# A change to a kernel

A Trainium2 kernel in raw Bass. Each change is traced through the code before it is run; then its result is given, and at the end why.

## The inputs

From the reference program:

~~~python
kernel_name = 'mk_vit_tower_d1_tok_img768_r4_87a2d4'
~~~

The reference program's inputs, by name, type and shape:

~~~text
x: float32 [16, 3, 96, 96]
L0_tok_proj_w: float32 [192, 768]
L0_tok_proj_b: float32 [192]
L0_tok_cls_token: float32 [1, 1, 192]
L0_tok_pos_embedding: float32 [1, 37, 192]
L0_attn_W_qkv: float32 [192, 576]
L0_attn_W_proj: float32 [192, 192]
L0_attn_b_proj: float32 [192]
L0_attn_gamma: float32 [192]
L0_attn_beta: float32 [192]
L0_attn_random_features: float32 [64, 16]
L0_ffn_router_w: float32 [8, 192]
L0_ffn_w1: float32 [8, 192, 768]
L0_ffn_w2: float32 [8, 768, 192]
~~~

## The kernel

This version passes the check below. Parts that the changes do not touch are left out, as marked.

~~~python
from contextlib import ExitStack
import numpy as np
import concourse.bass as bass
from concourse import mybir
from concourse.alu_op_type import AluOpType as ALU
ACT = mybir.ActivationFunctionType
AX = mybir.AxisListType
F32 = mybir.dt.float32
F32R = mybir.dt.float32r
B, C, IMG, PATCH = 16, 3, 96, 16
NP = (IMG // PATCH) ** 2
N = NP + 1
TOK = B * N
HALF = TOK // 2
D = 192
DR = D - 128
KC = PATCH * PATCH * C // 128
T = -(-TOK // 128)
TP = 128 * T
LAST = TOK - 128 * (T - 1)
H, DH, M = 12, 16, 64
PAIRS = H // 2
HG = 4
NG = H // HG
IT = 3
S = -(-B // IT)
VW = DH + 1
E, F = 8, 768
FC = F // 128
WB = 2 * 128 + D
LN_EPS = 1e-5
DEN_EPS = 1e-6
QKV = NG * 128 + D
A_QK, A_V, A_RF, A_MASK = 0, NG * 128, QKV, QKV + HG * M
A_END = A_MASK + 4
B_P, B_R, B_GAM, B_BET, B_TRI = 0, D, D + E, 2 * D + E, 3 * D + E
B_END = B_TRI + E * E
R_QK, R_V, R_P, R_R = 0, NG * 128, NG * 128 + D, NG * 128 + 2 * D
R_END = R_R + E
def vit_tower(nc, xT, embed_w, pos_w, ident_w, att_a, att_b, att_r, expert_w, out):
    ctx = ExitStack()
    with ctx:
        def sb(name, shape, dt=F32):
            return ctx.enter_context(nc.sbuf_tensor(name, shape, dt))
        def psum(name, shape):
            return ctx.enter_context(nc.psum_tensor(name, shape, F32))
        def sem(name):
            return ctx.enter_context(nc.semaphore(name))
        tokP = psum("tokP", [128, 2, 512])
        turnP = psum("turnP", [128, 2, 512])
        featP = psum("featP", [128, 2, 2, 512])
        ident = sb("ident", [128, 128])
        wa = sb("wa", [128, A_END])
        wb = sb("wb", [128, B_END])
        wr = sb("wr", [DR + 1, R_END])
# ... lines 56 to 88 left out
        def early_sb(name, shape, dt=F32):
            return attention.enter_context(nc.sbuf_tensor(name, shape, dt))
        with ExitStack() as embedding:
            x_sb = embedding.enter_context(nc.sbuf_tensor("x_sb", [128, T, KC * 128], F32))
            embed_sb = embedding.enter_context(nc.sbuf_tensor("embed_sb", [128, KC, D], F32))
            pos_sb = embedding.enter_context(nc.sbuf_tensor("pos_sb", [N + 2, D + TP], F32))
        qp = early_sb("qp", [128, PAIRS, TOK])
        qa = early_sb("qa", [128, NG, TOK])
        ka = early_sb("ka", [128, NG, TOK])
# ... lines 98 to 101 left out
        w_in_h = early_sb("w_in_h", [128, 2, QKV], F32R)
        w_in_l = early_sb("w_in_l", [128, 2, QKV], F32R)
# ... lines 104 to 113 left out
        wa_landed = sem("wa_landed")
        wb_landed = sem("wb_landed")
        wr_landed = sem("wr_landed")
# ... lines 117 to 129 left out
        hb_ready = sem("hb_ready")
        xn_ready = sem("xn_ready")
        turned = sem("turned")
        win_high = sem("win_high")
        win_split = sem("win_split")
        xT_high = sem("xT_high")
        xT_split = sem("xT_split")
        x2_ready = sem("x2_ready")
        qk_done = sem("qk_done")
        q_copied = sem("q_copied")
        k_copied = sem("k_copied")
        q_ready = sem("q_ready")
        k_ready = sem("k_ready")
        v_done = sem("v_done")
        vm_ready = sem("vm_ready")
        kproj_done = sem("kproj_done")
        qproj_done = sem("qproj_done")
        kp_ready = sem("kp_ready")
        qp_ready = sem("qp_ready")
        kv_done = sem("kv_done")
        kv_low = sem("kv_low")
        kv_high = sem("kv_high")
        att_done = sem("att_done")
        bank_cleared = sem("bank_cleared")
        nmr_ready = sem("nmr_ready")
        xn2_ready = sem("xn2_ready")
# ... lines 156 to 163 left out
        hid_ready = sem("hid_ready")
        down_done = sem("down_done")
        summed = sem("summed")
        res_ready = sem("res_ready")
        dve_step = sem("dve_step")
        def y_tile(t):
            return featP[:, t // 2, t % 2, 0:D] if t < 4 else tokP[:, 1, 0:D]
        block = ctx.enter_context(nc.Block())
        @block.sync
        def _(sp):
            for half in range(2):
                c, w = KC * 128 // 2, KC * D // 2
                sp.dma_start(embed_sb[:].rearrange("p c d -> p (c d)")[:, w * half:w * (half + 1)],
                             embed_w[:, w * half:w * (half + 1)]).then_inc(embed_landed[half], 16)
                sp.dma_start(x_sb[:, 0, c * half:c * (half + 1)], xT[0][:, c * half:c * (half + 1)]).then_inc(first_landed[half], 16)
            sp.dma_start(pos_sb[:], pos_w).then_inc(pos_landed, 16)
            sp.dma_start(x_sb[:, 1, :], xT[1]).then_inc(x_landed[1], 16)
            sp.dma_start(ident[:], ident_w).then_inc(ident_landed, 16)
            sp.dma_start(x_sb[:, 2, :], xT[2]).then_inc(x_landed[2], 16)
            sp.dma_start(x_sb[:, 3, :], xT[3]).then_inc(x_landed[3], 16)
            sp.dma_start(wr[:], att_r).then_inc(wr_landed, 16)
            sp.dma_start(x_sb[:, 4, :], xT[4]).then_inc(x_landed[4], 16)
            sp.dma_start(wa[:], att_a).then_inc(wa_landed, 16)
            sp.dma_start(wb[:], att_b).then_inc(wb_landed, 16)
            for k in range(2):
                sp.dma_start(w_raw[:, k].rearrange("p c w -> p (c w)"), expert_w[k]).then_inc(w_landed[k], 16)
            def load(k, u):
                sp.wait_ge(w_split, (k - 1) * FC)
                src = expert_w[k] if isinstance(k, int) else expert_w[bass.ds(k, 1)].rearrange("k p w -> (k p) w")
                sp.dma_start(w_raw[:, u].rearrange("p c w -> p (c w)"), src).then_inc(w_landed[u], 16)
            sp.wait_ge(w_split, 2 * FC)
            with sp.Fori(1, E // 2) as i:
                load(i * 2, 0)
                load(i * 2 + 1, 1)
            load(E, 0)
            for t in range(T):
                n = 128 if t < T - 1 else LAST
                sp.wait_ge(res_ready, t + 1)
                sp.dma_start(out[128 * t:128 * t + n, :], res[0:n, t, :]).then_inc(out_stored, 16)
            sp.wait_ge(out_stored, 16 * T)
        @block.gpsimd
        def _(pool):
            nc.gpsimd.memset(mhalf[:], -0.5).then_inc(pool_const, 1)
            nc.gpsimd.memset(kv[:], 0.0).then_inc(pool_const, 1)
            nc.gpsimd.memset(oTa[:, TOK:TP], 0.0).then_inc(pool_const, 1)
            nc.gpsimd.memset(oTb[0:DR, TOK:TP], 0.0).then_inc(pool_const, 1)
            pool.wait_ge(pool_const, 4)
            nc.gpsimd.memset(oTb[DR:DR + 1, :], 1.0).then_inc(pool_const, 1)
            pool.wait_ge(pool_const, 5)
            def inverse_root(norm, t):
                pool.wait_ge(ve_ready[norm], t + 1)
                nc.gpsimd.tensor_tensor(rstd[:, norm, t:t + 1], ve[:, norm, t:t + 1], mhalf[:], ALU.pow).then_inc(rstd_ready[norm], 1)
            for t in range(T):
                inverse_root(0, t)
            pool.wait_ge(wb_landed, 16)
            for t in range(T):
                nc.gpsimd.tensor_tensor(hb[:, t, :], h[:, t, :], wb[:, B_BET:B_BET + D], ALU.add).then_inc(hb_ready, 1)
            for t in range(T + 1):
                if t < T:
                    inverse_root(1, t)
                if t >= 1:
                    inverse_root(2, t - 1)
        @block.scalar
        def _(act):
            for t in range(T + 1):
                if t < T:
                    act.wait_ge(embed_done, t + 1)
                    nc.scalar.copy(h[:, t, :], tokP[:, t % 2, 0:D]).then_inc(h_ready, 1)
                if t >= 1:
                    act.wait_ge(turned, t)
                    c = slice(128 * (t - 1), 128 * t)
                    nc.scalar.copy(xh[:, 0, c], turnP[:, (t - 1) % 2, 0:128]).then_inc(xT_high, 1)
                    nc.scalar.copy(xh[0:DR, 1, c], turnP[0:DR, (t - 1) % 2, 128:256]).then_inc(xT_high, 1)
                if t == 2:
                    act.wait_ge(wr_landed, 16)
                    for at in (0, DR):
                        nc.scalar.copy(w_in_h[at:at + DR, 1, :], wr[0:DR, R_QK:R_QK + QKV]).then_inc(win_high, 1)
                if t == 3:
                    act.wait_ge(wa_landed, 16)
                    nc.scalar.copy(w_in_h[:, 0, :], wa[:, A_QK:A_QK + QKV]).then_inc(win_high, 1)
            for i in range(2 * NG):
                n, g = i // NG, i % NG
                c = slice(HALF * n, HALF * (n + 1))
                act.wait_ge(qk_done, i + 1)
                nc.scalar.copy(ka[0:64, g, c], featP[64:128, (i // 2) % 2, i % 2, 0:HALF]).then_inc(k_copied, 1)
                act.wait_ge(k_copied, i + 1)
                nc.scalar.activation(ka[64:128, g, c], ka[0:64, g, c], ACT.Square).then_inc(k_ready, 1)
            def kv_rows_high(s):
                n = min(IT, B - IT * s)
                act.wait_ge(kv_done, s + 1)
                nc.scalar.activation(
                    kv[64:128, IT * s:IT * s + n, :, VW:2 * VW].rearrange("p i h v -> p h i v"),
                    turnP[64:128].rearrange("p b (h c) -> p (b h) c", c=128)[:, 0:PAIRS, 0:2 * VW * n].rearrange("p h (i v) -> p h i v", i=n)[:, :, :, VW:2 * VW],
                    ACT.Copy, scale=1.0 / M).then_inc(kv_high, 1)
            def high(k, u, j, cols=slice(0, WB)):
                nc.scalar.copy(wh[:, u, j, cols], w_raw[:, u, j, cols]).then_inc(w_high, 1)
            act.wait_ge(pool_const, 5)
            act.wait_ge(w_landed[0], 16)
            act.wait_ge(w_landed[1], 16)
            for s in range(S):
                rows = min(IT, B - IT * s) * N
                act.wait_ge(kproj_done, s + 1)
                if s >= 2:
                    act.wait_ge(kv_done, s - 1)
                nc.scalar.activation(kp[0:rows, s % 2, :], featP[0:rows, 0].rearrange("p b c -> p (b c)")[:, 0:H * M], ACT.Exp).then_inc(kp_ready, 1)
                act.wait_ge(qproj_done, s + 1)
                nc.scalar.activation(qp[:, s, :].rearrange("p (n t) -> p n t", n=2), featP[:, 1, :, 0:HALF], ACT.Exp).then_inc(qp_ready, 1)
                if s >= 1:
                    kv_rows_high(s - 1)
                high(0, 0, s, slice(0, 256))
                high(1, 1, s)
            kv_rows_high(S - 1)
            def take_oT(k):
                act.wait_ge(o_turned, k + 1)
                c = slice(4 * N * k, 4 * N * (k + 1))
                for dst, at, rows in ((oTa, 0, 128), (oTb, 256, DR)):
                    nc.scalar.copy(dst[0:rows, c].rearrange("p (i n) -> p i n", n=N),
                                   turnP[0:rows, k % 2, at:at + 256].rearrange("p (i n) -> p i n", n=64)[:, :, 0:N]).then_inc(oT_ready, 1)
            for k in range(4):
                take_oT(k)
            for t in range(T + 1):
                if t < T:
                    act.wait_ge(nmr_ready, t + 1)
                    nc.scalar.activation(xn2[:, t, 0:D], res[:, t, :], ACT.Identity, bias=nmr[:, t:t + 1],
                                         scale=rstd[:, 2, t:t + 1]).then_inc(xn2_ready, 1)
                    nc.scalar.activation(xn2[:, t, D:256], res[:, t, 128:D], ACT.Identity, bias=nmr[:, t:t + 1],
                                         scale=rstd[:, 2, t:t + 1]).then_inc(xn2_ready, 1)
                if t >= 1:
                    act.wait_ge(turned, T + t)
                    c = slice(128 * (t - 1), 128 * t)
                    src = turnP[:, (t - 1) % 2, 0:256].rearrange("p (h n) -> p h n", h=2)
                    nc.scalar.copy(xh[:, :, c], src).then_inc(x2_high, 1)
                    nc.scalar.copy(x2[:, :, c], src).then_inc(x2_ready, 1)
            act.wait_ge(lg_ready, 1)
            nc.scalar.activation(pe_[:], lg[:], ACT.Exp).then_inc(pexp_ready, 1)
            def gelu(e, u, j, first=False):
                act.wait_ge(up_done, e * FC + j + 1)
                src = featP[:, j % 2, :, 0:HALF]
                nc.scalar.activation(hh[:, u, j, 0:TOK].rearrange("p (n t) -> p n t", n=2), src, ACT.Gelu_apprx_tanh)
                if not (first and j < 2):
                    act.wait_ge(hid_split, e * FC + j - 1)
                nc.scalar.activation(act_full[:, j % 2, :].rearrange("p (n t) -> p n t", n=2), src,
                                     ACT.Gelu_apprx_tanh).then_inc(hid_ready, 1)
            def stage(e, u, first=False):
                act.wait_ge(w_landed[u], (e - u) * 8 + 32)
                act.wait_ge(up_done if first else down_done, FC if first else e * T)
                for j in range(FC):
                    high(e + 2, u, j)
                    gelu(e + 1, 1 - u, j)
# ... lines 313 to 319 left out
        def _(pe):
            def keep_clock(n, bank=0):
                for _ in range(n):
                    pe.matmul(tokP[:, bank, 256:384], spare[:], spare[:], start=True, stop=True)
            pe.wait_ge(spare_ready, 1)
            keep_clock(8)
            def turn(t):
                pe.wait_ge(xn_ready, t + 1)
                if t >= 2:
                    pe.wait_ge(xT_split, 2 * (t - 1))
                pe.transpose(turnP[:, t % 2, 0:128], xn1[:, t, 0:128], ident[:])
                pe.transpose(turnP[0:DR, t % 2, 128:256], xn1[:, t, 128:D], ident[:]).then_inc(turned, 1)
            for t in range(T):
                if t < T:
# ... lines 334 to 342 left out
                    if t == 0:
                        pe.wait_ge(pos_landed, 16)
                    pe.matmul(tokP[:, t % 2, 0:D], pos_sb[:, D + 128 * t:D + 128 * (t + 1)], pos_sb[:, 0:D], start=False, stop=True).then_inc(embed_done, 1)
                if t == 2:
                    pe.wait_ge(ident_landed, 16)
                if t >= 2:
                    turn(t - 2)
            def values(s):
                rows = min(IT, B - IT * s) * N
                c = slice(IT * N * s, IT * N * s + rows)
                v = slice(NG * 128, QKV)
                if s >= 2:
                    pe.wait_ge(vm_ready, s - 1)
                terms = [(xh[:, 0, c], w_in_h[:, 0, v]), (xh[:, 0, c], w_in_l[:, 0, v]), (xl[:, c], w_in_h[:, 0, v]),
                         (xh[:, 1, c], w_in_h[:, 1, v]),
                         (xh[0:DR, 1, c], w_in_l[0:DR, 1, v])]
                for k, (x, weights) in enumerate(terms):
                    mm = pe.matmul(tokP[0:rows, s % 2, 0:D], x, weights, start=(k == 0), stop=(k == len(terms) - 1))
                mm.then_inc(v_done, 1)
            pe.wait_ge(win_split, 2)
            pe.wait_ge(win_high, 3)
            pe.wait_ge(xT_split, 4)
            pe.wait_ge(h_ready, T)
            values(0)
            values(1)
            for i in range(2 * NG):
                n, g = i // NG, i % NG
                if i in (1, 2):
                    turn(T - 3 + i)
                pe.wait_ge(xT_split, 2 * (3 if n == 0 else T))
                if i >= 4:
                    pe.wait_ge(q_copied, i - 3)
                    pe.wait_ge(k_copied, i - 3)
                c = slice(HALF * n, HALF * (n + 1))
                bank = featP[:, (i // 2) % 2, i % 2, 0:HALF]
                w = slice(128 * g, 128 * (g + 1))
                terms = [(w_in_h[:, 0, w], xh[:, 0, c]), (w_in_h[:, 0, w], xl[:, c]), (w_in_l[:, 0, w], xh[:, 0, c]),
                         (w_in_h[:, 1, w], xh[:, 1, c]), (w_in_l[0:DR, 1, w], xh[0:DR, 1, c])]
                for k, (weights, x) in enumerate(terms):
                    mm = pe.matmul(bank, weights, x, start=(k == 0), stop=(k == len(terms) - 1))
                mm.then_inc(qk_done, 1)
            def key_sums(s):
                n = min(IT, B - IT * s)
                pe.wait_ge(kp_ready, s + 1)
                pe.wait_ge(vm_ready, s + 1)
                if s >= 1:
                    pe.wait_ge(kv_low, s)
                    pe.wait_ge(kv_high, s)
                for p in range(PAIRS):
                    mm = pe.matmul(turnP[:, p // 4, 128 * (p % 4):128 * (p % 4) + 2 * VW * n].rearrange("p (i v) -> p i v", i=n),
                                   kp[0:n * N, s % 2, 128 * p:128 * (p + 1)],
                                   vm[0:n * N, s % 2, 0:n, 2 * p:2 * p + 2, :].rearrange("p i h v -> p i (h v)"), start=True, stop=True)
                mm.then_inc(kv_done, 1)
            for s in range(S):
                rows = min(IT, B - IT * s) * N
                c = slice(IT * N * s, IT * N * s + rows)
                if s == 0:
                    pe.wait_ge(k_ready, 2 * NG)
                    pe.wait_ge(q_ready, 2 * NG)
                else:
                    pe.wait_ge(kp_ready, s)
                for g in range(NG):
                    mm = pe.matmul(featP[0:rows, 0, g // 2, 256 * (g % 2):256 * (g % 2) + HG * M], ka[:, g, c], wa[:, A_RF:A_RF + HG * M], start=True, stop=True)
                mm.then_inc(kproj_done, 1)
                if s >= 1:
                    pe.wait_ge(qp_ready, s)
                for n in range(2):
                    mm = pe.matmul(featP[:, 1, n, 0:HALF], wa[:, A_RF + 128 * (s % 2):A_RF + 128 * (s % 2 + 1)],
                                   qa[:, s // 2, HALF * n:HALF * (n + 1)], start=True, stop=True)
                mm.then_inc(qproj_done, 1)
                if s >= 1:
                    key_sums(s - 1)
                if s + 2 < S:
                    values(s + 2)
            key_sums(S - 1)
            pe.wait_ge(qp_ready, S)
            pe.wait_ge(kv_low, S)
            pe.wait_ge(kv_high, S)
            pe.wait_ge(bank_cleared, 1)
            def router(t):
                pe.wait_ge(x2_ready, t + 1)
                c = slice(128 * t, 128 * (t + 1))
                logits = tokP[:, 0, E * t:E * (t + 1)]
                pe.matmul(logits, x2[:, 0, c], wb[:, B_R:B_R + E], start=True, stop=False)
                pe.matmul(logits, x2[0:DR, 1, c], wr[0:DR, R_R:R_R + E], start=False, stop=True).then_inc(router_done, 1)
            def project(t):
                if t == 0:
                    pe.wait_ge(wb_landed, 16)
                if t == T - 1:
                    pe.wait_ge(vm_ready, S)
                pe.wait_ge(oT_ready, 2 * (-(-min(128 * (t + 1), TOK) // (4 * N))))
                c = slice(128 * t, 128 * (t + 1))
                y = y_tile(t)
                pe.matmul(y, ident[:], xn1[:, t, :], start=True, stop=False)
                pe.matmul(y, oTa[:, c], wb[:, B_P:B_P + D], start=False, stop=False)
                pe.matmul(y, oTb[:, c], wr[:, R_P:R_P + D], start=False, stop=True).then_inc(y_done, 1)
            def turn_o(k):
                pe.wait_ge(o_ready, k + 1)
                if k >= 2:
                    pe.wait_ge(oT_ready, 2 * (k - 1))
                for gg in range(2):
                    f = o[:, k, H * gg:H * (gg + 1), :].rearrange("p h d -> p (h d)")
                    pe.transpose(turnP[:, k % 2, 128 * gg:128 * (gg + 1)], f[:, 0:128], ident[:])
                    mm = pe.transpose(turnP[0:DR, k % 2, 256 + 128 * gg:256 + 128 * (gg + 1)], f[:, 128:D], ident[:])
                mm.then_inc(o_turned, 1)
            for k in range(4):
                for gg in range(2):
                    for half in range(2):
                        b = 4 * k + 2 * gg + half
                        for p in range(PAIRS):
                            at = 2 * VW * (PAIRS * gg + p)
                            mm = pe.matmul(featP[64 * half:64 * half + N, k // 2, k % 2, at:at + 2 * VW],
                                           qp[:, p, N * b:N * (b + 1)], kv[:, b, p, :], start=True, stop=True)
                mm.then_inc(att_done, 1)
                if k >= 1:
                    turn_o(k - 1)
                if k >= 2:
                    project(k - 2)
            turn_o(3)
            for t in range(2, T):
                project(t)
# ... lines 464 to 473 left out
            def up(e, u, j, first=False, halves=(0, 1)):
                pe.wait_ge(w_split, 2 * j + 1 if first else e * FC + j + 1)
                if not (first and j < 2):
                    pe.wait_ge(hid_ready, e * FC + j - 1)
                a, b = slice(0, 128), slice(128, 256)
                terms = [(wh[:, u, j, a], xh[:, 0]), (wh[:, u, j, a], xl[:]), (wl[:, u, j, a], xh[:, 0]),
                         (wh[:, u, j, b], xh[:, 1]),
# ... lines 481 to 485 left out
                if 1 in halves:
                    mm.then_inc(up_done, 1)
            def down(e, u, t, first=False):
                if t == 0:
# ... lines 490 to 500 left out
                for j in range(FC):
                    pe.matmul(tokP[0:n, bank, 0:2 * D].rearrange("p (k d) -> p k d", k=2), hh[:, u, j, c], whl[:, 1 - u, j, :, w],
                              start=(j == 0), stop=(j == FC - 1), skip_group_check=True)
                    mm = pe.matmul(tokP[0:n, bank, 0:D], hl[:, u, j, c], wh[:, 1 - u, j, w], start=False, stop=(j == FC - 1), skip_group_check=True)
                mm.then_inc(down_done, 1)
            def stage(e, u, first=False):
                for j in range(FC):
                    up(e + 1, 1 - u, j)
                    if j >= 1:
                        down(e, u, j - 1, first)
# ... lines 511 to 526 left out
        def _(dve):
            steps = [0]
            def mark(ins):
                steps[0] += 1
                ins.then_inc(dve_step, 1)
                return steps[0]
            def link(ins):
                dve.wait_ge(dve_step, mark(ins))
            def moments(norm, t, src):
                link(nc.vector.bn_stats(stat[:, norm, t, :], src))
                link(nc.vector.bn_aggr(mv[:, norm, t, :], stat[:, norm, t, :]))
                add_eps(norm, t)
            def add_eps(norm, t):
                nc.vector.tensor_scalar(ve[:, norm, t:t + 1], mv[:, norm, t, 1:2], LN_EPS, None, ALU.add).then_inc(ve_ready[norm], 1)
            def normalise(norm, t, src, dst):
                dve.wait_ge(rstd_ready[norm], t + 1)
                nc.vector.tensor_scalar(dst[:, t, :], src[:, t, :], mv[:, norm, t, 0:1], rstd[:, norm, t:t + 1],
                                        ALU.subtract, ALU.mult).then_inc(xn_ready, 1)
            nc.vector.memset(spare[:], 0.0).then_inc(spare_ready, 1)
            nc.vector.memset(featP[:, :, :, HALF:2 * H * VW], 0.0).then_inc(bank_cleared, 1)
            for t in range(T + 2):
                if t < T:
                    dve.wait_ge(h_ready, t + 1)
                    moments(0, t, h[:, t, :])
                if 1 <= t <= T:
                    normalise(0, t - 1, h, xn1)
                if t >= 2:
                    c = slice(128 * (t - 2), 128 * (t - 1))
                    dve.wait_ge(xT_high, 2 * (t - 1))
                    nc.vector.tensor_tensor(xl[:, c], turnP[:, t % 2, 0:128], xh[:, 0, c].bitcast(F32), ALU.subtract).then_inc(xT_split, 1)
                    nc.vector.tensor_tensor(xh[DR:128, 1, c], turnP[0:DR, t % 2, 128:256], xh[0:DR, 1, c].bitcast(F32),
                                            ALU.subtract).then_inc(xT_split, 1)
                if t == 2:
                    dve.wait_ge(win_high, 1)
                    nc.vector.tensor_tensor(w_in_l[0:DR, 1, :], wr[0:DR, R_QK:R_QK + QKV], w_in_h[0:DR, 1, :].bitcast(F32),
                                            ALU.subtract).then_inc(win_split, 1)
                if t == 3:
                    dve.wait_ge(win_high, 3)
                    nc.vector.tensor_tensor(w_in_l[:, 0, :], wa[:, A_QK:A_QK + QKV], w_in_h[:, 0, :].bitcast(F32),
                                            ALU.subtract).then_inc(win_split, 1)
                if t == 4:
                    for u in range(2):
                        nc.vector.tensor_copy(vm[:, u, :, :, DH:VW].rearrange("p i h v -> p i (h v)"),
                                              wa[0:IT * N, A_MASK:A_MASK + IT].unsqueeze(2).broadcast_to([IT * N, IT, H]))
            for i in range(2 * NG):
                n, g = i // NG, i % NG
                c = slice(HALF * n, HALF * (n + 1))
                dve.wait_ge(qk_done, i + 1)
                nc.vector.tensor_copy(qa[0:64, g, c], featP[0:64, (i // 2) % 2, i % 2, 0:HALF]).then_inc(q_copied, 1)
                dve.wait_ge(q_copied, i + 1)
                nc.vector.tensor_tensor(qa[64:128, g, c], qa[0:64, g, c], qa[0:64, g, c], ALU.mult).then_inc(q_ready, 1)
            def mask_values(s):
                n = min(IT, B - IT * s)
                rows = n * N
                dve.wait_ge(v_done, s + 1)
                if s >= 2:
                    dve.wait_ge(kv_done, s - 1)
                nc.vector.tensor_tensor(
                    vm[0:rows, s % 2, 0:n, :, 0:DH],
                    tokP[0:rows, s % 2, 0:D].rearrange("p (h d) -> p h d", d=DH).unsqueeze(1).broadcast_to([rows, n, H, DH]),
                    wa[0:rows, A_MASK:A_MASK + n].unsqueeze(2).unsqueeze(3).broadcast_to([rows, n, H, DH]),
                    ALU.mult).then_inc(vm_ready, 1)
            def kv_rows_low(s):
                n = min(IT, B - IT * s)
                dve.wait_ge(kv_done, s + 1)
                nc.vector.tensor_scalar(
                    kv[0:64, IT * s:IT * s + n, :, 0:VW].rearrange("p i h v -> p h i v"),
                    turnP[0:64].rearrange("p b (h c) -> p (b h) c", c=128)[:, 0:PAIRS, 0:2 * VW * n].rearrange("p h (i v) -> p h i v", i=n)[:, :, :, 0:VW],
                    1.0 / M, None, ALU.mult).then_inc(kv_low, 1)
            def low(k, u, j, cols=slice(0, WB)):
                dve.wait_ge(w_high, 2 * j + k + 1 if isinstance(k, int) and k < 2 else k * FC + j + 1)
                nc.vector.tensor_tensor(wl[:, u, j, cols], w_raw[:, u, j, cols], wh[:, u, j, cols].bitcast(F32), ALU.subtract).then_inc(w_split, 1)
            dve.wait_ge(pool_const, 5)
            for s in range(S):
                mask_values(s)
                if s >= 1:
                    kv_rows_low(s - 1)
                    low(0, 0, s - 1, slice(0, 256))
                    low(1, 1, s - 1)
            kv_rows_low(S - 1)
            low(0, 0, S - 1, slice(0, 256))
            low(1, 1, S - 1)
            for k in range(4):
                dve.wait_ge(att_done, k + 1)
                both = featP[:, k // 2, k % 2, 0:2 * H * VW].rearrange("p (h v) -> p h v", v=VW)
                link(nc.vector.tensor_scalar(den[:, k, :].unsqueeze(2), both[:, :, DH:VW], DEN_EPS, None, ALU.add))
                link(nc.vector.reciprocal(rden[:, k, :], den[:, k, :]))
                nc.vector.tensor_tensor(o[:, k], both[:, :, 0:DH], rden[:, k, :].unsqueeze(2).broadcast_to([128, 2 * H, DH]),
                                        ALU.mult).then_inc(o_ready, 1)
            dve.wait_ge(wb_landed, 16)
            dve.wait_ge(hb_ready, T)
            def x2_low(t):
                c = slice(128 * t, 128 * (t + 1))
                dve.wait_ge(x2_ready, t + 1)
                nc.vector.tensor_tensor(xl[:, c], x2[:, 0, c], xh[:, 0, c].bitcast(F32), ALU.subtract)
                nc.vector.tensor_tensor(xh[64:128, 1, c], x2[64:128, 1, c], xh[64:128, 1, c].bitcast(F32), ALU.subtract).then_inc(x2_split, 1)
            mark_of = {}
            def need(*what):
                dve.wait_ge(dve_step, mark_of[what])
            for t in range(T + 4):
                a, b, c, d = t, t - 1, t - 2, t - 4
                if a < T:
                    dve.wait_ge(y_done, a + 1)
                    mark_of["stats1", a] = mark(nc.vector.bn_stats(stat[:, 1, a, :], y_tile(a)))
                if 0 <= b < T:
                    dve.wait_ge(rstd_ready[1], b + 1)
                    mark_of["affine", b] = mark(nc.vector.scalar_tensor_tensor(
                        out=res[:, b, :], in0=y_tile(b), scalar=mv[:, 1, b, 0:1], in1=wb[:, B_GAM:B_GAM + D], op0=ALU.subtract, op1=ALU.mult))
                if a < T:
                    need("stats1", a)
# ... lines 637 to 644 left out
                if 0 <= c < T:
                    dve.wait_ge(rstd_ready[2], c + 1)
                    nc.vector.scalar_tensor_tensor(out=nmr[:, c:c + 1], in0=mv[:, 2, c, 0:1], scalar=-1.0, in1=rstd[:, 2, c:c + 1],
                                                   op0=ALU.mult, op1=ALU.mult).then_inc(nmr_ready, 1)
                if 0 <= b < T:
                    need("residual", b)
# ... lines 651 to 658 left out
            def hidden_low(e, u, j):
                dve.wait_ge(hid_ready, e * FC + j + 1)
                nc.vector.tensor_tensor(hl[:, u, j, 0:TOK], act_full[:, j % 2, :], hh[:, u, j, 0:TOK].bitcast(F32), ALU.subtract).then_inc(hid_split, 1)
            dve.wait_ge(router_done, T)
            logits = tokP[:, 0, 0:T * E].rearrange("p (t e) -> p t e", e=E)
            link(nc.vector.tensor_reduce(lmax[:].unsqueeze(2), logits, AX.X, ALU.max))
            nc.vector.tensor_tensor(lg[:], logits, lmax[:].unsqueeze(2).broadcast_to([128, T, E]), ALU.subtract).then_inc(lg_ready, 1)
            hidden_low(0, 0, 0)
            dve.wait_ge(pexp_ready, 1)
            link(nc.vector.tensor_reduce(psumr[:].unsqueeze(2), pe_[:], AX.X, ALU.add))
            link(nc.vector.reciprocal(prec[:], psumr[:]))
# ... lines 670 to 684 left out
            def add_expert(e, u, t, first=False):
                bank = (u * T + t) % 2
                dve.wait_ge(down_done, e * T + t + 1)
                n = 128 if t < T - 1 else LAST
                g = gate[0:n, t, e:e + 1] if isinstance(e, int) else gate[0:n, t, bass.ds(e, 1)]
# ... lines 690 to 697 left out
            def stage(e, u, first=False):
                for j in range(FC):
                    low(e + 2, u, j)
                    hidden_low(e + 1, 1 - u, j)
                    if j >= 1:
                        if j == 1 and not first:
                            dve.wait_ge(summed, e * T)
                        add_expert(e, u, j - 1, first)
            stage(0, 0, True)
            with dve.Fori(1, E // 2) as i:
                stage(i * 2 - 1, 1)
                stage(i * 2, 0)
            dve.wait_ge(summed, (E - 1) * T)
            for t in range(T):
                add_expert(E - 1, 1, t)
                dve.wait_ge(summed, (E - 1) * T + t + 1)
                n = 128 if t < T - 1 else LAST
                nc.vector.tensor_tensor(res[0:n, t, :], res[0:n, t, :], res_low[0:n, t, :], ALU.add).then_inc(res_ready, 1)
def kernel(x, L0_tok_proj_w, L0_tok_proj_b, L0_tok_cls_token, L0_tok_pos_embedding, L0_attn_W_qkv, L0_attn_W_proj,
# ... lines 717 to 720 left out
    def rows(a, n):
        return np.concatenate([a, np.zeros((n - a.shape[0], a.shape[1]), f32)])
# ... lines 723 to 749 left out
    att_a = np.concatenate([w_qk[:128], w_v[:128], rf, image], axis=1)
    att_b = np.concatenate([w_p[:128], w_r[:128], *wide], axis=1)
    att_r = np.concatenate([rows(w_qk[128:], DR + 1), rows(w_v[128:], DR + 1),
                            np.concatenate([w_p[128:], np.asarray(L0_attn_b_proj)[None]]), rows(w_r[128:], DR + 1)], axis=1)
# ... lines 754 to 763 left out
    for name, a in (("xT", xT), ("embed_w", embed_w), ("pos_w", pos_w), ("ident_w", np.eye(128, dtype=f32)), ("att_a", att_a),
                    ("att_b", att_b), ("att_r", att_r), ("expert_w", expert_w)):
        arrays[name] = np.ascontiguousarray(a)
        args.append(nc.dram_tensor(name, a.shape, F32, kind="ExternalInput").ap())
    args.append(nc.dram_tensor("out", (TOK, D), F32, kind="ExternalOutput").ap())
# ... lines 769 to 772 left out
~~~

## The check

Each version is built for the chip and then run in the instruction-level simulator with its race detector on. The run must end, and the outputs must be finite and agree with the reference within bounds. A version can fail by a data race, a semaphore race, a deadlock, NaN or inf, wrong values, a read of memory that it has not written, or a refusal by the build. The simulator fills memory that was never written with NaN and refuses most reads of bytes that still belong to an earlier tile.

## Change 1, to the kernel above

~~~diff
--- before.py
+++ after.py
@@ -137,7 +137,6 @@
         x2_ready = sem("x2_ready")
         qk_done = sem("qk_done")
         q_copied = sem("q_copied")
-        k_copied = sem("k_copied")
         q_ready = sem("q_ready")
         k_ready = sem("k_ready")
         v_done = sem("v_done")
@@ -167,7 +166,7 @@
         res_ready = sem("res_ready")
         dve_step = sem("dve_step")
         def y_tile(t):
-            return featP[:, t // 2, t % 2, 0:D] if t < 4 else tokP[:, 1, 0:D]
+            return featP[:, 1 - t // 2, t % 2, 0:D] if t < 4 else tokP[:, 1, 0:D]
         block = ctx.enter_context(nc.Block())
         @block.sync
         def _(sp):
@@ -178,12 +177,12 @@
                 sp.dma_start(x_sb[:, 0, c * half:c * (half + 1)], xT[0][:, c * half:c * (half + 1)]).then_inc(first_landed[half], 16)
             sp.dma_start(pos_sb[:], pos_w).then_inc(pos_landed, 16)
             sp.dma_start(x_sb[:, 1, :], xT[1]).then_inc(x_landed[1], 16)
+            sp.dma_start(wr[:], att_r).then_inc(wr_landed, 16)
+            sp.dma_start(wa[:], att_a).then_inc(wa_landed, 16)
             sp.dma_start(ident[:], ident_w).then_inc(ident_landed, 16)
             sp.dma_start(x_sb[:, 2, :], xT[2]).then_inc(x_landed[2], 16)
             sp.dma_start(x_sb[:, 3, :], xT[3]).then_inc(x_landed[3], 16)
-            sp.dma_start(wr[:], att_r).then_inc(wr_landed, 16)
             sp.dma_start(x_sb[:, 4, :], xT[4]).then_inc(x_landed[4], 16)
-            sp.dma_start(wa[:], att_a).then_inc(wa_landed, 16)
             sp.dma_start(wb[:], att_b).then_inc(wb_landed, 16)
             for k in range(2):
                 sp.dma_start(w_raw[:, k].rearrange("p c w -> p (c w)"), expert_w[k]).then_inc(w_landed[k], 16)
@@ -215,6 +214,12 @@
                 nc.gpsimd.tensor_tensor(rstd[:, norm, t:t + 1], ve[:, norm, t:t + 1], mhalf[:], ALU.pow).then_inc(rstd_ready[norm], 1)
             for t in range(T):
                 inverse_root(0, t)
+            for i in range(2 * NG):
+                n, g = i // NG, i % NG
+                c = slice(HALF * n, HALF * (n + 1))
+                pool.wait_ge(q_copied, i + 1)
+                nc.gpsimd.tensor_tensor(qa[64:128, g, c], qa[0:64, g, c], qa[0:64, g, c], ALU.mult).then_inc(q_ready, 1)
+            pool.wait_ge(q_ready, 2 * NG)
             pool.wait_ge(wb_landed, 16)
             for t in range(T):
                 nc.gpsimd.tensor_tensor(hb[:, t, :], h[:, t, :], wb[:, B_BET:B_BET + D], ALU.add).then_inc(hb_ready, 1)
@@ -225,29 +230,27 @@
                     inverse_root(2, t - 1)
         @block.scalar
         def _(act):
+            act.wait_ge(wr_landed, 16)
+            for at in (0, DR):
+                nc.scalar.copy(w_in_h[at:at + DR, 1, :], wr[0:DR, R_QK:R_QK + QKV]).then_inc(win_high, 1)
             for t in range(T + 1):
                 if t < T:
                     act.wait_ge(embed_done, t + 1)
                     nc.scalar.copy(h[:, t, :], tokP[:, t % 2, 0:D]).then_inc(h_ready, 1)
+                if t == 0:
+                    act.wait_ge(wa_landed, 16)
+                    nc.scalar.copy(w_in_h[:, 0, :], wa[:, A_QK:A_QK + QKV]).then_inc(win_high, 1)
                 if t >= 1:
                     act.wait_ge(turned, t)
                     c = slice(128 * (t - 1), 128 * t)
                     nc.scalar.copy(xh[:, 0, c], turnP[:, (t - 1) % 2, 0:128]).then_inc(xT_high, 1)
                     nc.scalar.copy(xh[0:DR, 1, c], turnP[0:DR, (t - 1) % 2, 128:256]).then_inc(xT_high, 1)
-                if t == 2:
-                    act.wait_ge(wr_landed, 16)
-                    for at in (0, DR):
-                        nc.scalar.copy(w_in_h[at:at + DR, 1, :], wr[0:DR, R_QK:R_QK + QKV]).then_inc(win_high, 1)
-                if t == 3:
-                    act.wait_ge(wa_landed, 16)
-                    nc.scalar.copy(w_in_h[:, 0, :], wa[:, A_QK:A_QK + QKV]).then_inc(win_high, 1)
             for i in range(2 * NG):
                 n, g = i // NG, i % NG
                 c = slice(HALF * n, HALF * (n + 1))
                 act.wait_ge(qk_done, i + 1)
-                nc.scalar.copy(ka[0:64, g, c], featP[64:128, (i // 2) % 2, i % 2, 0:HALF]).then_inc(k_copied, 1)
-                act.wait_ge(k_copied, i + 1)
-                nc.scalar.activation(ka[64:128, g, c], ka[0:64, g, c], ACT.Square).then_inc(k_ready, 1)
+                nc.scalar.copy(ka[0:64, g, c], featP[64:128, (i // 2) % 2, i % 2, 0:HALF])
+                nc.scalar.activation(ka[64:128, g, c], featP[64:128, (i // 2) % 2, i % 2, 0:HALF], ACT.Square).then_inc(k_ready, 1)
             def kv_rows_high(s):
                 n = min(IT, B - IT * s)
                 act.wait_ge(kv_done, s + 1)
@@ -257,17 +260,21 @@
                     ACT.Copy, scale=1.0 / M).then_inc(kv_high, 1)
             def high(k, u, j, cols=slice(0, WB)):
                 nc.scalar.copy(wh[:, u, j, cols], w_raw[:, u, j, cols]).then_inc(w_high, 1)
+            def query_exp(s):
+                act.wait_ge(qproj_done, s + 1)
+                nc.scalar.activation(qp[:, s, :].rearrange("p (n t) -> p n t", n=2), featP[:, 1, :, 0:HALF], ACT.Exp).then_inc(qp_ready, 1)
             act.wait_ge(pool_const, 5)
             act.wait_ge(w_landed[0], 16)
             act.wait_ge(w_landed[1], 16)
+            query_exp(0)
             for s in range(S):
                 rows = min(IT, B - IT * s) * N
                 act.wait_ge(kproj_done, s + 1)
                 if s >= 2:
                     act.wait_ge(kv_done, s - 1)
                 nc.scalar.activation(kp[0:rows, s % 2, :], featP[0:rows, 0].rearrange("p b c -> p (b c)")[:, 0:H * M], ACT.Exp).then_inc(kp_ready, 1)
-                act.wait_ge(qproj_done, s + 1)
-                nc.scalar.activation(qp[:, s, :].rearrange("p (n t) -> p n t", n=2), featP[:, 1, :, 0:HALF], ACT.Exp).then_inc(qp_ready, 1)
+                if s + 1 < PAIRS:
+                    query_exp(s + 1)
                 if s >= 1:
                     kv_rows_high(s - 1)
                 high(0, 0, s, slice(0, 256))
@@ -372,7 +379,7 @@
                 pe.wait_ge(xT_split, 2 * (3 if n == 0 else T))
                 if i >= 4:
                     pe.wait_ge(q_copied, i - 3)
-                    pe.wait_ge(k_copied, i - 3)
+                    pe.wait_ge(k_ready, i - 3)
                 c = slice(HALF * n, HALF * (n + 1))
                 bank = featP[:, (i // 2) % 2, i % 2, 0:HALF]
                 w = slice(128 * g, 128 * (g + 1))
@@ -393,32 +400,35 @@
                                    kp[0:n * N, s % 2, 128 * p:128 * (p + 1)],
                                    vm[0:n * N, s % 2, 0:n, 2 * p:2 * p + 2, :].rearrange("p i h v -> p i (h v)"), start=True, stop=True)
                 mm.then_inc(kv_done, 1)
+            def query_features(s):
+                g = s // 2
+                pe.wait_ge(q_ready, NG + g + 1)
+                if s == 0:
+                    pe.wait_ge(k_ready, 4)
+                else:
+                    pe.wait_ge(qp_ready, s)
+                for n in range(2):
+                    mm = pe.matmul(featP[:, 1, n, 0:HALF], wa[:, A_RF + 128 * (s % 2):A_RF + 128 * (s % 2 + 1)],
+                                   qa[:, g, HALF * n:HALF * (n + 1)], start=True, stop=True)
+                mm.then_inc(qproj_done, 1)
+            query_features(0)
             for s in range(S):
                 rows = min(IT, B - IT * s) * N
                 c = slice(IT * N * s, IT * N * s + rows)
                 if s == 0:
                     pe.wait_ge(k_ready, 2 * NG)
-                    pe.wait_ge(q_ready, 2 * NG)
+                    pe.wait_ge(q_copied, 2 * NG)
                 else:
                     pe.wait_ge(kp_ready, s)
                 for g in range(NG):
                     mm = pe.matmul(featP[0:rows, 0, g // 2, 256 * (g % 2):256 * (g % 2) + HG * M], ka[:, g, c], wa[:, A_RF:A_RF + HG * M], start=True, stop=True)
                 mm.then_inc(kproj_done, 1)
-                if s >= 1:
-                    pe.wait_ge(qp_ready, s)
-                for n in range(2):
-                    mm = pe.matmul(featP[:, 1, n, 0:HALF], wa[:, A_RF + 128 * (s % 2):A_RF + 128 * (s % 2 + 1)],
-                                   qa[:, s // 2, HALF * n:HALF * (n + 1)], start=True, stop=True)
-                mm.then_inc(qproj_done, 1)
+                if s + 1 < PAIRS:
+                    query_features(s + 1)
                 if s >= 1:
                     key_sums(s - 1)
                 if s + 2 < S:
                     values(s + 2)
-            key_sums(S - 1)
-            pe.wait_ge(qp_ready, S)
-            pe.wait_ge(kv_low, S)
-            pe.wait_ge(kv_high, S)
-            pe.wait_ge(bank_cleared, 1)
             def router(t):
                 pe.wait_ge(x2_ready, t + 1)
                 c = slice(128 * t, 128 * (t + 1))
@@ -437,6 +447,9 @@
                 pe.matmul(y, oTa[:, c], wb[:, B_P:B_P + D], start=False, stop=False)
                 pe.matmul(y, oTb[:, c], wr[:, R_P:R_P + D], start=False, stop=True).then_inc(y_done, 1)
             def turn_o(k):
+                if k == 0:
+                    pe.wait_ge(kv_low, S)
+                    pe.wait_ge(kv_high, S)
                 pe.wait_ge(o_ready, k + 1)
                 if k >= 2:
                     pe.wait_ge(oT_ready, 2 * (k - 1))
@@ -445,15 +458,22 @@
                     pe.transpose(turnP[:, k % 2, 128 * gg:128 * (gg + 1)], f[:, 0:128], ident[:])
                     mm = pe.transpose(turnP[0:DR, k % 2, 256 + 128 * gg:256 + 128 * (gg + 1)], f[:, 128:D], ident[:])
                 mm.then_inc(o_turned, 1)
+            pe.wait_ge(qp_ready, PAIRS)
+            pe.wait_ge(bank_cleared, 1)
             for k in range(4):
+                tiles = -(-min(4 * (k + 1), B) // IT)
+                pe.wait_ge(kv_low, tiles)
+                pe.wait_ge(kv_high, tiles)
                 for gg in range(2):
                     for half in range(2):
                         b = 4 * k + 2 * gg + half
                         for p in range(PAIRS):
                             at = 2 * VW * (PAIRS * gg + p)
-                            mm = pe.matmul(featP[64 * half:64 * half + N, k // 2, k % 2, at:at + 2 * VW],
+                            mm = pe.matmul(featP[64 * half:64 * half + N, 1 - k // 2, k % 2, at:at + 2 * VW],
                                            qp[:, p, N * b:N * (b + 1)], kv[:, b, p, :], start=True, stop=True)
                 mm.then_inc(att_done, 1)
+                if k == 0:
+                    key_sums(S - 1)
                 if k >= 1:
                     turn_o(k - 1)
                 if k >= 2:
@@ -544,10 +564,17 @@
                                         ALU.subtract, ALU.mult).then_inc(xn_ready, 1)
             nc.vector.memset(spare[:], 0.0).then_inc(spare_ready, 1)
             nc.vector.memset(featP[:, :, :, HALF:2 * H * VW], 0.0).then_inc(bank_cleared, 1)
+            dve.wait_ge(win_high, 1)
+            nc.vector.tensor_tensor(w_in_l[0:DR, 1, :], wr[0:DR, R_QK:R_QK + QKV], w_in_h[0:DR, 1, :].bitcast(F32),
+                                    ALU.subtract).then_inc(win_split, 1)
             for t in range(T + 2):
                 if t < T:
                     dve.wait_ge(h_ready, t + 1)
                     moments(0, t, h[:, t, :])
+                if t == 1:
+                    dve.wait_ge(win_high, 3)
+                    nc.vector.tensor_tensor(w_in_l[:, 0, :], wa[:, A_QK:A_QK + QKV], w_in_h[:, 0, :].bitcast(F32),
+                                            ALU.subtract).then_inc(win_split, 1)
                 if 1 <= t <= T:
                     normalise(0, t - 1, h, xn1)
                 if t >= 2:
@@ -556,14 +583,6 @@
                     nc.vector.tensor_tensor(xl[:, c], turnP[:, t % 2, 0:128], xh[:, 0, c].bitcast(F32), ALU.subtract).then_inc(xT_split, 1)
                     nc.vector.tensor_tensor(xh[DR:128, 1, c], turnP[0:DR, t % 2, 128:256], xh[0:DR, 1, c].bitcast(F32),
                                             ALU.subtract).then_inc(xT_split, 1)
-                if t == 2:
-                    dve.wait_ge(win_high, 1)
-                    nc.vector.tensor_tensor(w_in_l[0:DR, 1, :], wr[0:DR, R_QK:R_QK + QKV], w_in_h[0:DR, 1, :].bitcast(F32),
-                                            ALU.subtract).then_inc(win_split, 1)
-                if t == 3:
-                    dve.wait_ge(win_high, 3)
-                    nc.vector.tensor_tensor(w_in_l[:, 0, :], wa[:, A_QK:A_QK + QKV], w_in_h[:, 0, :].bitcast(F32),
-                                            ALU.subtract).then_inc(win_split, 1)
                 if t == 4:
                     for u in range(2):
                         nc.vector.tensor_copy(vm[:, u, :, :, DH:VW].rearrange("p i h v -> p i (h v)"),
@@ -573,8 +592,6 @@
                 c = slice(HALF * n, HALF * (n + 1))
                 dve.wait_ge(qk_done, i + 1)
                 nc.vector.tensor_copy(qa[0:64, g, c], featP[0:64, (i // 2) % 2, i % 2, 0:HALF]).then_inc(q_copied, 1)
-                dve.wait_ge(q_copied, i + 1)
-                nc.vector.tensor_tensor(qa[64:128, g, c], qa[0:64, g, c], qa[0:64, g, c], ALU.mult).then_inc(q_ready, 1)
             def mask_values(s):
                 n = min(IT, B - IT * s)
                 rows = n * N
@@ -608,7 +625,7 @@
             low(1, 1, S - 1)
             for k in range(4):
                 dve.wait_ge(att_done, k + 1)
-                both = featP[:, k // 2, k % 2, 0:2 * H * VW].rearrange("p (h v) -> p h v", v=VW)
+                both = featP[:, 1 - k // 2, k % 2, 0:2 * H * VW].rearrange("p (h v) -> p h v", v=VW)
                 link(nc.vector.tensor_scalar(den[:, k, :].unsqueeze(2), both[:, :, DH:VW], DEN_EPS, None, ALU.add))
                 link(nc.vector.reciprocal(rden[:, k, :], den[:, k, :]))
                 nc.vector.tensor_tensor(o[:, k], both[:, :, 0:DH], rden[:, k, :].unsqueeze(2).broadcast_to([128, 2 * H, DH]),
~~~

### Trace

1. Hunks in order.
- `k_copied` removed.
- `y_tile` bank becomes `featP[:, 1 - t // 2, t % 2]`.
- `wr` and `wa` loads are issued earlier.
- Pool takes the `qa[64:128]` square, waits on `q_copied`, increments `q_ready`.
- Scalar `w_in_h` copies move earlier. The `ka` square reads `featP[64:128]`, and the copy loses its increment.
- `query_exp` runs one step ahead.
- PE bank reuse waits on `k_ready`.
- `query_features` is new. `kproj` at s=0 waits on `q_copied`. The tail waits are removed.
- `turn_o(0)` gains `kv_low` and `kv_high` waits.
- Attention gets per-k kv waits and bank `1 - k // 2`. `key_sums(5)` moves after k=0.
- Vector `w_in_l` splits move earlier, the square is removed, and `both` takes bank `1 - k // 2`.

2. Constants: N=37, TOK=592, HALF=296, T=5, NG=3, S=6, PAIRS=6, VW=17, QKV=576. A bank `featP[:, a, b]` is written (a,b).

3. Early weight split. Do `w_in_h` and `w_in_l` overwrite live embedding memory? The `embedding` stack closes before `qp` is allocated, so the following tensors reuse those bytes.
- The embedding holds `x_sb` 5·768·4=15360 B, `embed_sb` 6·192·4=4608 B and `pos_sb` (192+640)·4=3328 B, 23296 B in total.
- `qp` takes 14208 B, `qa` 7104 B and `ka` 7104 B, 28416 B in total.
- Since 28416 > 23296, `w_in_h`, allocated after `ka`, starts beyond the reused range if allocation is in order.
- The first writes of `qa`, `ka` and `qp` follow `qk_done`, which follows `pe.wait_ge(h_ready, T)`.

4. `win_high` is still incremented in the order `wr` copy (1), `wr` copy (2), `wa` copy (3). Vector waits for 1, reads `w_in_h[0:DR, 1]`, then waits for 3 at t=1. Scalar's `wa` copy needs only `wr_landed`, `wa_landed` and `embed_done` 1, so no cycle forms. `bank_cleared` is issued before these waits. The mask copy at t=4 reads `wa` after `win_high` 3, which follows `wa_landed`.

5. The qk banks by i are 0→(0,0), 1→(0,1), 2→(1,0), 3→(1,1), 4→(0,0), 5→(0,1).
- Vector reads partitions 0:64 and scalar reads 64:128, twice now, so the quadrants are disjoint.
- Reuse at i=4 waits for `q_copied` 1 and `k_ready` 1. The increment sits on the Square, the last scalar reader.
- The copy without an increment precedes the Square on a queue that the Trainium skill's page "PSUM — Partial Sum Buffer" describes as strict FIFO. The two write disjoint partitions of `ka`, and neither reads the other's output.
- `kproj` waits for `k_ready` 6, after both.

6. Pool square. Its operands are `qa` in SBUF only, which is legal for GpSimd. Both inputs start at partition 0. Each instruction waits for `q_copied` i+1. Consecutive squares touch different (g, c) regions, so no Pool read depends on the previous Pool write. `inverse_root(0, ·)` ends before these and depends only on vector's first loop. The `hb` reads of `h[:, t]` follow `ve_ready`, as the order of waits on Pool gives.

7. `query_features(0)` writes (1,0) and (1,1), last filled by qk i=2 and i=3.
- `q_ready` ≥ 4 implies `q_copied` ≥ 4, so the vector reads are done. `k_ready` ≥ 4 covers the scalar reads.
- It reads `qa[:, 0]`, both halves, written at i=0 and i=3. These are the 1st and 4th increments, and NG+0+1=4.
- For s=2,3 (g=1) it needs i=4, and the wait is 5. For s=4,5 it needs i=5, and the wait is 6.
- Can a later square's increment meet the wait early? All increments come from one engine, each core works through instructions in order, and the count n arrives with square n.
- For s≥1, `qp_ready` s frees the banks.

8. `kproj(0)` writes (0,0) and (0,1) after `k_ready` 6 and `q_copied` 6. Later trips wait for `kp_ready` s.

9. Progress in the s loop.
- PE order: qf0, kproj s, qf(s+1), key_sums(s−1), values(s+2).
- Scalar order: qexp0, kp exp s, qexp(s+1), kv_rows_high(s−1).
- s=0: qf1 needs qexp0, which needs qf0 and the weight landings.
- s=2: kp exp 2 needs `kv_done` 1, issued by PE at s=1. key_sums(1) needs `kv_high` 1, from scalar at s=1.
- s=5: there is no qf. key_sums(4) needs `kv_low` 4 and `kv_high` 4, from s=4 on both engines. `qp_ready` reaches 6 at scalar s=4.
Every wait has an earlier producer.

10. Attention. tiles = 2, 3, 4, 6 for k=0..3. Images 0–3 lie in tiles 0,1, images 4–7 in tiles 1,2, images 8–11 in tiles 2,3, and images 12–15 in tiles 4,5, so the counts cover them.
- k=0 writes (1,0) and k=1 writes (1,1), both after `qp_ready` 6, the last reader of those banks.
- k=2 writes (0,0) and k=3 writes (0,1). Their last reader is kp exp 5. `key_sums(5)`, issued after k=0, waits for `kp_ready` 6 before either.
- `key_sums(5)` needs `vm_ready` 6, `kv_low` 5 and `kv_high` 5, none of which depends on attention.
- Vector runs `kv_rows_low(5)` before waiting on `att_done`, and PE reaches `key_sums(5)` without `o_ready`, so no cycle forms.
- Attention k=0..2 reads `kv` images 0–11 while rows for images 12–15 are written, which are different bytes.

11. `turnP`. `key_sums(5)` overwrites it after `kv_low` and `kv_high` 5. `turn_o(0)` waits for both at 6 before transposing. The removed tail waits (`qp_ready`, `kv_low`, `kv_high`, `bank_cleared`) all reappear.

12. Unwritten rows. `both` reads all 128 partitions, columns 0:408, and attention writes only 0:37 and 64:101. In all four banks, columns 0:296 were written on 128 partitions by qk and 296:408 by the memset. The values are finite leftovers or zeros, with `DEN_EPS` added. The (1,·) and (0,·) leftovers swap between k values but keep the same kind. `take_oT` keeps only `0:N` of each 64 columns, so those rows are dropped.

13. `y_tile(t)` matches attention bank t.
- project(0) at k=2 follows `turn_o(1)`, which waits for `o_ready` 2, so (1,0) is free.
- project(1) follows `o_ready` 3.
- project(2) and project(3) follow `turn_o(3)`, which waits for `o_ready` 4.
- Vector reads `y_tile` through the same function, after `y_done`.

14. The later `up` writes to `featP[:, j % 2]` now meet y tiles 2,3 in (0,·) for j=0. The calls that order `up(0, ·)` after the y reads stand in left-out lines, and no verdict is drawn from them. The printed operand `xh` for all tokens comes from `xn2`, which comes from `res`, which comes from the y reads.

15. Weighing. No step reached a certain fault. Space does not grow, and all new operands are legal. The riskiest new access is attention k=2 writing (0,0) against the kp exp 5 read. It is closed by `pe.wait_ge(kp_ready, s + 1)` in `key_sums(S - 1)`. Next comes the early `w_in_h` write, which the byte sum of step 3 places clear of the embedding. The forecast is a pass.

Verdict before the run: it passes the check (chance of passing: 77 in 100).

### Result

The version passed the check.

## Why change 1 passed

A near version failed with a data race:

~~~text
RaceCondition: Serialization hazard (Pool instruction with Q7 core 0 writing SBUF partitions 64-79 then Pool instruction with Q7 core 4 writing SBUF partitions 64-79): the earlier instruction is Pool instruction #21 and engine Pool is only synchronized with Pool instructions through #15 when the current instruction issues; two Q7 cores both reading, or both writing, the same 16 SBUF partitions at the same time can corrupt data and hang the Pool engine (seen on trn2 hardware). Make the Pool engine wait for the earlier instruction's completion before it issues the current one.
Earlier instruction:
[cut]
~~~

From that version to this one:

~~~diff
--- before.py
+++ after.py
@@ -220,4 +220,5 @@
                 pool.wait_ge(q_copied, i + 1)
                 nc.gpsimd.tensor_tensor(qa[64:128, g, c], qa[0:64, g, c], qa[0:64, g, c], ALU.mult).then_inc(q_ready, 1)
+            pool.wait_ge(q_ready, 2 * NG)
             pool.wait_ge(wb_landed, 16)
             for t in range(T):
~~~

The closest point of failure is Pool, which now squares `qa`. Each square reads `qa[0:64, g, c]` and writes `qa[64:128, g, c]`, so input and output sit 64 partitions apart. The message names Q7 core 0 writing partitions 64-79 in the earlier instruction, and core 4 writing them in the later one. The pair is cut, but it is likely the last square and the first `hb[:, t, :]` add, which spans 128 partitions and follows only `pool.wait_ge(wb_landed, 16)`.

The deciding rule comes from the message: two Q7 cores both reading, or both writing, the same 16 partitions at once can corrupt data and hang Pool, whatever the bytes. The Trainium skill's page "GPSIMD Engine Reference" says that consecutive Pool instructions are no barrier between cores.

`pool.wait_ge(q_ready, 2 * NG)` holds Pool until all 6 squares complete, and it is the only difference from the failing version. The six squares share one partition layout, so likely no two cores meet among them. Before the change, the square ran on the vector engine. Neither version was run on a chip.

The trace in hindsight. The pass was forecast without its closest risk. Between Pool instructions, step 6 tested only read-after-write, and it never examined `pool.wait_ge(q_ready, 2 * NG)`. Step 15 therefore ranked the (0,0) bank reuse first, while the near run puts the risk at the square-to-`hb` boundary. Steps 5, 7, 10 and 11 carried other closures. Step 3 assumed in-order allocation across left-out declarations. Step 14 left open an order that left-out PE lines decide. The pass settles those doubts for the simulator only.

To carry over. When work moves to GpSimd with input and output on different partitions, compare it with the Pool instructions before and after it.
